# A change to a kernel

A Trainium2 kernel in raw Bass. Each change is traced through the code before it is run; then its result is given, and at the end why.

## The kernel

This version passes the check below. Parts that the changes do not touch are left out, as marked.

~~~python
from contextlib import ExitStack
import numpy as np
import concourse.bass as bass
from concourse import mybir
ALU = mybir.AluOpType
ACT = mybir.ActivationFunctionType
AX = mybir.AxisListType.X
F32 = mybir.dt.float32
BF16 = mybir.dt.bfloat16
U32 = mybir.dt.uint32
T = 64
D = 256
KT = D // 128
# ... lines 14 to 29 left out
PAIRS = NH // 2
# ... lines 31 to 33 left out
NQ = 2 * GROUPS
NE = 18
FF = 176
FH = FF // 2
# ... lines 38 to 50 left out
def k_major(m):
    k, n = m.shape
    return m.reshape(k // 128, 128, n).transpose(1, 0, 2).reshape(128, -1)
def rows(m):
    out = np.zeros((128, m.shape[1]), np.float32)
    out[:m.shape[0]] = m
    return out
# ... lines 58 to 63 left out
def expert_columns(a):
    e, r, i = a.shape
    out = np.zeros((i, e, e, r), np.float32)
    for n in range(e):
        out[:, n, n, :] = a[n].T
    return out.reshape(i, -1)
def column(v):
    return v.reshape(-1, 128).T
def by_head(w):
# ... lines 73 to 81 stand in the diff
    + [(2, "f0_gate", 2048), (2, "f0_up", 2048), (2, "f0_routed", 784), (2, "f0_down", 2048)]
    + [(3, "x1", 1024), (4, "a1", 2048)]
    + [(5, "f1_gate", 280), (5, "f1_lora", 1792)] + [(5, f"f1_experts{n}", 1536) for n in range(4)]
    + [(6, "x2_qx0", 2048), (6, "x2_qx1", 2048), (6, "x2_q0", 2048), (6, "x2_q1", 2048), (6, "x2_k", 2048),
       (6, "x2_v", 2048), (6, "x2_kx", 2048), (6, "x2_vx", 2048)]
    + [(6, f"x2_proj{n}", 2048) for n in range(4)]
# ... lines 88 to 94 stand in the diff
    cat = lambda *p: np.concatenate(p, 1)
    last = int(name[-1]) if name[-1].isdigit() else 0
    half = lambda n, i: k_major(np.ascontiguousarray(a[n][1024 * i:1024 * (i + 1)].T))
    if name == "pre":
        return cat(tr("L0_xattn_Wk"), k_major(cat(a["L0_xattn_Wv"].T, a["L1_xattn_Wkv"])))
# ... lines 100 to 124 left out
    if name.startswith("f1_experts"):
        two = [cat(k_major(a["L1_ffn_gate_up_proj"][e]), a["L1_ffn_down_proj"][e]) for e in (2 * last, 2 * last + 1)]
# ... lines 127 to 148 left out
    if name == "f2_gate":
        return tr("L2_ffn_W_in_base")
    if name == "f2_up":
        return tr("L2_ffn_W_up_base")
    if name == "f2_down":
        return tr("L2_ffn_W_down")
    if name == "x3":
        return cat(*(tr(f"L3_xattn_{w}") for w in ("wq", "wk", "wv", "wo")))
    if name == "a3":
# ... lines 158 to 169 stand in the diff
    r = {"bv0": a["L0_xattn_bv"], "bo0": a["L0_xattn_bo"], "a0_qkv": a["L0_attn_bqkv"], "a0_out": a["L0_attn_bo"],
         "kv1": a["L1_xattn_bkv"], "q1": a["L1_xattn_bq"], "out1": a["L1_xattn_bp"],
         "a1_qkv": by_head(a["L1_attn_b_qkv"][None])[0], "a1_out": a["L1_attn_b_out"],
         "a2_qkv": np.concatenate([a["L2_attn_bq"], for_query_groups(a["L2_attn_bk"]).ravel(),
                                   for_query_groups(a["L2_attn_bv"]).ravel()]),
         "a2_out": a["L2_attn_bo"], "a3_out": a["L3_attn_bo"], "f3_bias": a["L3_ffn_bias"]}
    qkv = [n for n, _ in ROW_BIASES if n.endswith("_qkv")]
    part = lambda n, i: r[n][D * i:D * (i + 1)]
# ... lines 178 to 189 stand in the diff
         "head_ln": np.stack([x2(n) for n in ("qln_w", "qln_b", "kln_w", "kln_b", "qxln_w", "qxln_b",
                                              "kxln_w", "kxln_b")], 1),
         "smooth": column(x2("proj_smooth")),
         "scales": np.broadcast_to(np.array([np.asarray(s).reshape(()) for s in scalars], np.float32), (128, 6)),
         "ln1_w": column(a["L2_ffn_ln1_w"]), "ln2_w": column(a["L2_ffn_ln2_w"]),
         "a3_b": np.concatenate([column(a["L3_attn_" + n]) for n in ("bq", "bk", "bv")], 1),
# ... lines 196 to 203 stand in the diff
             ("heads16", 8), ("heads8", 16), ("neg_half", 1), ("earlier8", 64), ("earlier16", 256),
             ("rope1", 8), ("rope2", 16), ("two_heads", 2), ("dft", 2 * FREQ), ("idft", 2 * T))
def rope_table(angle):
    cos, sin = np.cos(angle), np.sin(angle)
    return np.tile(np.concatenate([cos, cos, -sin, sin], 1), (2, 1))
# ... lines 209 to 228 left out
    return np.concatenate([rows(np.asarray(c[n], np.float32)) for n, _ in CONSTANTS], 1)
# ... lines 230 to 249 left out
def perceiver(nc, io, first=0, last=11):
# ... lines 251 to 255 left out
    pieces = [p for p in PIECES if runs(p[0]) or (p[0] == -1 and sweep)]
    piece_no = {n: k for k, (_, n, _) in enumerate(pieces)}
# ... lines 258 to 261 left out
    with ExitStack() as stack:
        def sb(name, shape, dt=F32):
# ... lines 264 to 271 stand in the diff
                           ("f2_attn_ready", 8, 1), ("x3_factor_ready", 9, 1), ("a3_kv_ready", 10, 1), ("a3_product_ready", 10, 1), ("a3_y_ready", 10, 1)),
# ... lines 273 to 286 left out
            "logits_psum": (("f0_logits_psum", 2, 1), ("f1_logits_psum", 5, 1), ("f3_logits_psum", 11, 1)),
# ... lines 288 to 303 stand in the diff
        }
        shared_by = {name: by for by, signals in shared.items() for name, _, _ in signals}
        def sem(name):
            name = shared_by.get(name, name)
            if name not in sems:
                sems[name] = stack.enter_context(nc.semaphore(name))
            return sems[name]
        def since(name, n):
            for other, s, times in shared[shared_by[name]]:
                if other == name:
                    return n
                if runs(s):
                    n = n + times
# ... lines 317 to 324 left out
        xnT = sb("xnT", [128, KT, 2, T])
# ... lines 326 to 332 left out
        S = sb("S", [128, SK])
# ... lines 334 to 340 left out
        ps = stack.enter_context(nc.psum_tensor("ps", [128, 8, 512], F32))
        psf = ps[:, :, :].rearrange("p b n -> p (b n)")
        def bank(b, n=512, p=128):
            return ps[0:p, b, 0:n]
        def C(name):
            a, w = constant_at[name]
            return consts[:, a:a + w]
        def V(name):
            a, w = column_at[name]
            return cols[:, a:a + w]
# ... lines 351 to 353 left out
        def scratch(a, n, p=128):
            return S[0:p, a:a + n]
        def cut(ap, *dims):
            if len(dims) == 2:
                return ap.rearrange("p (a b) -> p a b", a=dims[0])
            return ap.rearrange("p (a b c) -> p a b c", a=dims[0], b=dims[1])
        def spread(ap, axis, n):
            shape = list(ap.shape)
            return ap.unsqueeze(axis).broadcast_to(shape[:axis] + [n] + shape[axis:])
        late = [n for n, (_, name, _) in enumerate(pieces) if runs(9) and name in F3_LATE]
# ... lines 364 to 370 stand in the diff
            n = piece_no[name]
            if n in late:
                eng.wait_ge(sem("weights_late"), 16 * (late.index(n) + 1))
                return
            eng.wait_ge(sem(f"weights_in{n % NSLOT}"), 16 * (n // NSLOT + 1))
        weights_used = sem("weights_used")
        steps = {"dve": 0, "act": 0, "pool": 0}
        def link(eng, name, ins):
            steps[name] += 1
            ins.then_inc(sem(name + "_step"), 1)
            eng.wait_ge(sem(name + "_step"), steps[name])
# ... lines 382 to 405 left out
        def norm_pool(pool, n):
            k = norm_no[n]
            if k == 0:
                pool.wait_ge(sem("constants_in"), 16)
# ... lines 410 to 416 stand in the diff
            if transposed_no[n] == 0:
# ... lines 418 to 421 left out
            for k in range(KT):
                ins = pe.transpose(ps[:, 7, k * T:(k + 1) * T], src[:, k * 128:(k + 1) * 128], C("ident")[0:T, 0:T])
            ins.then_inc(sem("normT_psum"), 1)
        def norm_scalar(act, n):
            act.wait_ge(sem("normT_psum"), transposed_no[n] + 1)
            act.copy(xnT[:, :, 0, :], cut(bank(7, KT * T), KT, T)).then_inc(sem("normT_ready"), 1)
# ... lines 428 to 433 left out
        def residual_vector(dve, s, product, ready):
            dve.wait_ge(*ready)
            if s in biased:
                dve.wait_ge(sem("x_biased"), biased.index(s) + 1)
            link(dve, "dve", dve.tensor_tensor(x[:, :], x[:, :], product, ALU.add))
# ... lines 439 to 457 left out
        def out_scalar(act, s):
            k = outs.index(s)
            act.wait_ge(sem("attendedT_psum"), k + 1)
            act.copy(attendedT[:, :, :], cut(bank(7, KT * T), KT, T)).then_inc(sem("attendedT_ready"), 1)
# ... lines 462 to 486 left out
        def mha_tensor(pe, s, n, meanwhile=None):
# ... lines 488 to 492 left out
            for k in range(KT):
                of_dims = cut(w[:, 768 * k:768 * k + 768], 3, D)
                for c in range(2):
                    ins = pe.matmul(ps[rows_of(c), 0, :], xnT[:, k, 0, :], of_dims[:, c:3:2 - c, :], start=k == 0, stop=k == KT - 1,
                                    skip_group_check=True)
# ... lines 498 to 509 left out
            for c in range(2):
                pe.wait_ge(sem("mha_keys_ready"), 2 * u + c + 1)
                for half in range(2):
                    part = keys[:, half, mha_part(g, c), :].rearrange("p h t -> p (h t)")
                    ins = pe.matmul(ps[rows_of(half), m_scores_bank[c], 0:g // 2 * T], m_qT[:, half, :], part, start=not masked, stop=True,
                                    skip_group_check=True)
# ... lines 516 to 536 left out
            pe.wait_ge(sem("attended"), outs.index(s) + 1)
            pe.transpose(ps[:, 7, 0:128], m_attended, C("ident")).then_inc(sem("attendedT_psum"), 1)
            project_out(pe, s, w[:, 1536:2048], MHA[s]["piece"])
        def mha_vector(dve, s):
# ... lines 541 to 545 left out
                ins = dve.tensor_tensor(m_qkv, bank(0), R(m["bias"], 128)[:, 0:2 * D], ALU.add)
# ... lines 547 to 562 left out
            dve.tensor_copy(values[0:T, :, 0:d], v[0:T, :, 0, :]).then_inc(sem("untold"), 1)
# ... lines 564 to 566 left out
            dve.tensor_scalar(m_qT, qT, m["scale"], None, ALU.mult).then_inc(sem("untold"), 1)
# ... lines 568 to 626 left out
        def rows_of(c):
            return slice(T * c, T * c + T)
# ... lines 629 to 674 left out
            pe.wait_ge(sem("f0_hidden"), since("f0_hidden", 1))
            for m in range(4):
                pe.transpose(ps[:, 2, 128 * m:128 * m + 128], f0_act[:, 128 * m:128 * m + 128], C("ident"))
            pe.wait_ge(sem("f0_hidden"), since("f0_hidden", 2))
            pe.transpose(ps[:, 3, 0:T], f0_small, C("ident")[0:T, 0:T]).then_inc(sem("f0_hT_psum"), 1)
            pe.wait_ge(sem("f0_hT"), since("f0_hT", 1))
# ... lines 681 to 693 left out
                dve.wait_ge(sem("f0_tanh"), since("f0_tanh", part + 1))
                if part == 0:
                    dve.wait_ge(sem("f0_part_psum"), 2)
                silu_vector(dve, hidden, g, u, sem("f0_hidden"))
# ... lines 698 to 715 left out
            act.activation(f0_act, bank(0), ACT.Tanh, scale=0.5).then_inc(sem("f0_tanh"), 1)
            act.wait_ge(sem("f0_hidden_psum"), since("f0_hidden_psum", 1))
            act.activation(f0_small, ps[0:T, 4, 0:128], ACT.Tanh, scale=0.5).then_inc(sem("f0_tanh"), 1)
            narrow_values(act, 6, 7, 8)
            act.wait_ge(sem("f0_hT_psum"), since("f0_hT_psum", 1))
            act.copy(f0_h, cut(bank(2), 4, 2 * T)).then_inc(sem("f0_hT"), 1)
# ... lines 722 to 737 left out
        def f1_tensor(pe):
# ... lines 739 to 757 left out
            def up(n):
                weights_here(pe, f"f1_experts{n}")
                if n >= 2:
                    pe.wait_ge(sem("f1_hidden"), since("f1_hidden", n - 1))
# ... lines 762 to 769 left out
            def turn(n):
                pe.wait_ge(sem("f1_hidden"), since("f1_hidden", n + 1))
                if n >= 2:
                    pe.wait_ge(sem("f1_hT"), since("f1_hT", n - 1))
                pe.transpose(ps[:, 6 + n % 2, 0:2 * T], f1_act[n % 2], C("ident")).then_inc(sem("f1_hT_psum"), 1)
            def down(n):
                pe.wait_ge(sem("f1_hT"), since("f1_hT", n + 1))
                for i in range(2):
                    e = 2 * n + i
                    pe.matmul(ps[rows_of(i), 1, 128:256], f1_h[:, e, :], f1_down_a[:, 128 * e:128 * e + 128], start=n == 0, stop=n == 3,
                              skip_group_check=True)
                if n >= 2:
                    pe.wait_ge(sem("f1_added"), since("f1_added", n - 1))
# ... lines 783 to 786 left out
                ins.then_inc(sem("f1_expert_psum"), 1)
                pe.wait_ge(sem("f1_expert_psum"), since("f1_expert_psum", n + 1))
# ... lines 789 to 799 left out
            pe.transpose(ps[:, 0, 64:64 + T], f1_down_low, C("ident")[0:T, 0:T]).then_inc(sem("f1_down_lowT_psum"), 1)
            pe.wait_ge(sem("f1_down_lowT_ready"), since("f1_down_lowT_ready", 1))
# ... lines 802 to 824 left out
                dve.wait_ge(sem("f1_expert_psum"), since("f1_expert_psum", n + 1))
# ... lines 826 to 830 left out
                ins.then_inc(sem("f1_added"), 1)
                dve.wait_ge(sem("f1_added"), since("f1_added", n + 1))
            for n in range(4):
                dve.wait_ge(sem("f1_tanh"), since("f1_tanh", n + 1))
                b = bank(2 + n % 2, 256)
                silu_vector(dve, f1_act[n % 2], b[:, 0:128], b[:, 128:256], sem("f1_hidden"))
# ... lines 837 to 839 left out
            dve.wait_ge(sem("f1_expert_psum"), since("f1_expert_psum", 4))
# ... lines 841 to 846 left out
        def f1_scalar(act):
# ... lines 848 to 853 left out
                    act.wait_ge(sem("f1_hT_psum"), since("f1_hT_psum", n - 1))
                act.activation(f1_act[n % 2], bank(2 + n % 2, 128), ACT.Tanh, scale=0.5)\
                   .then_inc(sem("f1_tanh"), 1)
            def copy(n):
                act.wait_ge(sem("f1_hT_psum"), since("f1_hT_psum", n + 1))
                act.copy(f1_h[:, 2 * n:2 * n + 2, :], cut(ps[:, 6 + n % 2, 0:2 * T], 2, T)).then_inc(sem("f1_hT"), 1)
# ... lines 860 to 864 left out
            act.wait_ge(sem("f1_down_lowT_psum"), since("f1_down_lowT_psum", 1))
            act.copy(f1_down_lowT, ps[:, 0, 64:64 + T]).then_inc(sem("f1_down_lowT_ready"), 1)
# ... lines 867 to 878 left out
        def f2_tensor(pe):
# ... lines 880 to 902 left out
            pe.transpose(ps[0:16, 2, 0:T], f2_mod, C("ident")[0:T, 0:T]).then_inc(sem("f2_modT_psum"), 1)
            busy(pe, 2, 3)
            pe.wait_ge(sem("f2_modT_ready"), since("f2_modT_ready", 1))
# ... lines 906 to 911 left out
            pe.wait_ge(sem("f2_hidden"), since("f2_hidden", 1))
            for m in range(4):
                ins = pe.transpose(ps[:, 0, 128 * m:128 * m + 128], f2_act[:, 128 * m:128 * m + 128], C("ident"))
            ins.then_inc(sem("f2_hiddenT_psum"), 1)
            pe.wait_ge(sem("f2_hiddenT"), since("f2_hiddenT", 1))
            weights_here(pe, "f2_down")
            split_down(pe, 6, f2_h, W("f2_down")).then_inc(sem("f2_out_psum"), 1)
            pe.wait_ge(sem("f2_out_psum"), since("f2_out_psum", 1))
            pe.sem_inc(weights_used, 1)
        def f2_vector(dve):
# ... lines 922 to 924 left out
            dve.wait_ge(sem("projected"), outs.index(8) + 1)
# ... lines 926 to 928 left out
            dve.wait_ge(sem("f2_gate_tanh"), since("f2_gate_tanh", 1))
            dve.wait_ge(sem("f2_ups_psum"), since("f2_ups_psum", 1))
            silu_vector(dve, f2_act, f2_g, f2_u, sem("f2_hidden"))
            norm_scale(dve, 8, xn)
            link(dve, "dve", dve.tensor_tensor(x[:, :], x[:, :], xn[:, :], ALU.add))
            residual_vector(dve, 8, bank(6, D, T), (sem("f2_out_psum"), since("f2_out_psum", 1)))
            link(dve, "dve", dve.tensor_tensor(x[:, :], x[:, :], ps[rows_of(1), 6, 0:D], ALU.add))
        def f2_scalar(act):
# ... lines 937 to 946 left out
            act.copy(f2_attnT, src).then_inc(sem("f2_attnT_ready"), 1)
            act.wait_ge(sem("f2_low_psum"), since("f2_low_psum", 1))
            act.activation(f2_mod, ps[0:T, 0, 0:16], ACT.Tanh).then_inc(sem("f2_tanh"), 1)
            act.wait_ge(sem("f2_modT_psum"), since("f2_modT_psum", 1))
            act.copy(f2_modT, ps[0:16, 2, 0:T]).then_inc(sem("f2_modT_ready"), 1)
            act.wait_ge(sem("f2_hidden_psum"), since("f2_hidden_psum", 1))
            act.activation(f2_act, f2_g, ACT.Tanh, scale=0.5).then_inc(sem("f2_gate_tanh"), 1)
            act.wait_ge(sem("f2_hiddenT_psum"), since("f2_hiddenT_psum", 1))
            act.copy(f2_h, cut(bank(0), 4, 2 * T)).then_inc(sem("f2_hiddenT"), 1)
# ... lines 956 to 967 left out
        def a3_tensor(pe):
# ... lines 969 to 1002 left out
            ins.then_inc(sem("a3_out_psum"), 1)
            pe.wait_ge(sem("a3_out_psum"), since("a3_out_psum", 1))
            pe.sem_inc(weights_used, 1)
        def a3_vector(dve):
# ... lines 1007 to 1014 left out
                    ins = dve.tensor_scalar(out, ps[:, 0, (2 * i + k) * T:(2 * i + k + 1) * T], V("a3_b")[:, 2 * i + k:2 * i + k + 1],
                                            None, ALU.add)
# ... lines 1017 to 1023 left out
                            ins = dve.tensor_scalar(out, src, weight, V("conv_b")[:, 2 * i + k:2 * i + k + 1], ALU.mult, ALU.add)
# ... lines 1025 to 1040 left out
                ins = dve.scalar_tensor_tensor(a3_y[:, k, :], a3_kv[:, k, :], V("d_skip")[:, k:k + 1], ps[:, 4, k * T:(k + 1) * T],
                                               ALU.mult, ALU.add)
            link(dve, "dve", ins)
            dve.tensor_tensor(a3_y, a3_y, a3_conv[:, 0, :, :], ALU.mult).then_inc(sem("a3_y_ready"), 1)
            residual_vector(dve, 10, bank(6, D, T), (sem("a3_out_psum"), since("a3_out_psum", 1)))
        def a3_scalar(act):
            norm_scalar(act, 10)
            act.wait_ge(sem("a3_kvN_psum"), since("a3_kvN_psum", 1))
            act.copy(a3_kvN, ps[0:T, 1, 0:D]).then_inc(sem("a3_kvN_ready"), 1)
# ... lines 1050 to 1054 left out
        STAGES[10] = (a3_tensor, a3_vector, a3_scalar, a3_pool)
        f3_s, f3_chosen = scratch(0, 16, T), scratch(16, 16, T)
# ... lines 1057 to 1125 stand in the diff
            link(dve, "dve", dve.tensor_tensor(f3_s, f3_s, R("f3_bias"), ALU.add))
            rank_vector(dve, f3_s, 16, 4, C("earlier16"), f3_greater, f3_equal, f3_chosen)
            link(dve, "dve", dve.tensor_tensor(f3_s, f3_s, f3_chosen, ALU.mult))
            link(dve, "dve", dve.tensor_reduce(f3_sum, f3_s, AX, ALU.add))
            link(dve, "dve", dve.tensor_scalar(f3_sum, f3_sum, 1e-8, None, ALU.max))
            link(dve, "dve", dve.reciprocal(f3_sum, f3_sum))
# ... lines 1132 to 1180 stand in the diff
        sw_kT = cut(scratch(2048, 2 * TWO), KT, TWO)
        sw_features = scratch(2560, 2048, TILE).rearrange("p (r s n) -> p r s n", r=4, s=2)
# ... lines 1183 to 1206 left out
        def sweep_tensor(pe):
# ... lines 1208 to 1290 left out
            last = 2 * (NC - 1)
            keys_T(last, 0, 0, subs(NC - 1), NC // 2 + 1)
            pair_step(last, 0, 0, 0, subs(NC - 1))
            pe.wait_ge(sem("sw_keysT"), last)
# ... lines 1295 to 1297 left out
            pe.wait_ge(sem("sw_keysT"), last + 1)
            pe.wait_ge(sem("sw_v1_used"), last + 1)
# ... lines 1300 to 1303 left out
        def sweep_scalar(act):
            def copy_kT(pair, n):
# ... lines 1306 to 1308 left out
                for o in range(KT):
                    act.activation(sw_kT[:, o, 0:n * TILE], ps[:, sw_keys_bank, TWO * o:TWO * o + n * TILE], ACT.Identity,
                                   bias=V("bk0")[:, o:o + 1]).then_inc(sem("sw_kT"), 1)
# ... lines 1312 to 1315 left out
            def relu(pair, n):
                act.wait_ge(sem("sw_features_psum"), pair + 1)
                if not (isinstance(pair, int) and pair == 0):
                    act.wait_ge(sem("sw_added"), pair)
                src = ps[0:TILE, sw_features_bank:sw_features_bank + 4, :].rearrange("p r (s n) -> p r s n", s=2)
                act.activation(sw_features[:, :, 0:n, :], src[:, :, 0:n, :], ACT.Relu).then_inc(sem("sw_features"), 1)
# ... lines 1322 to 1331 left out
            last = 2 * (NC - 1)
            pair_step(last, subs(NC - 1))
            copy_keysT(last, subs(NC - 1))
            act.wait_ge(sem("sw_added"), last + 1)
            act.copy(sw_sums_copy, cut(bank(sw_sums_bank, 256), KT, 128)).then_inc(sem("sw_sums_copied"), 1)
# ... lines 1337 to 1361 left out
                   .then_inc(sem("untold"), 1)
# ... lines 1363 to 1602 left out
        def x1_vector(dve):
# ... lines 1604 to 1614 left out
            by_pair = cut(x1_step, PAIRS, 2)
# ... lines 1616 to 1631 left out
                    ins.then_inc(sem("untold"), 1)
# ... lines 1633 to 1672 left out
        def x1_scalar(act):
            norm_scalar(act, 3)
            def exp(j, e):
# ... lines 1676 to 1678 left out
                act.activation(x1_probs(j, e).bitcast(mybir.dt.int16), x1_scores_of[j % 2][:, a:a + n], ACT.Exp, scale=x1_row_step[:, j:j + 1],
                               bias=x1_bias[j % 2], accum_out=x1_sum[j % 2][:, e:e + 1]).then_inc(sem("x1_exp"), 1)
# ... lines 1681 to 1731 left out
        def x2_tensor(pe):
# ... lines 1733 to 1735 left out
            def block(i):
                name, which, _ = x2_blocks[i]
# ... lines 1738 to 1740 left out
                for k in range(KT):
                    heads = W(name)[:, 1024 * k:1024 * k + 1024].rearrange("p (j e n) -> p j e n", e=2, n=GD)
                    for e in range(2):
                        ins = pe.matmul(ps[rows_of(e), i, :], x2_in[:, which, k, :], heads[:, :, e, :], start=k == 0, stop=k == KT - 1,
                                        skip_group_check=True)
# ... lines 1746 to 1748 left out
            def turn(i):
                pe.wait_ge(sem("x2_block_normed"), i + 1)
                if i >= 2:
                    pe.wait_ge(sem("x2_heads_ready"), i - 1)
                for h in range(4):
                    ins = pe.transpose(ps[:, 6 + i % 2, 128 * h:128 * h + 128], x2_normed[i % 2][:, h, :], C("ident"))
                ins.then_inc(sem("x2_block_turned"), 1)
# ... lines 1756 to 1827 left out
                pe.transpose(ps[:, 4, 0:128], x2_lanes_top, C("ident")).then_inc(sem("x2_topT_psum"), 1)
# ... lines 1829 to 1924 left out
        def x2_vector(dve):
            norm_twice_vector(dve, 6.5, LN_EPS)
            link(dve, "dve", dve.reciprocal(x2_inv_scale, V("in_scale")))
            scales = V("scales")[:, 0:3]
# ... lines 1929 to 1994 left out
            def scale(g, c, weighed):
# ... lines 1996 to 2022 left out
                dve.tensor_scalar(x2_diag, C("ident"), x2_small[:, 0:1], 128.0, ALU.mult, ALU.mult).then_inc(sem("x2_diag"), 1)
# ... lines 2024 to 2148 left out
        def x2_scalar(act):
# ... lines 2150 to 2154 left out
            def normalise(i):
                act.wait_ge(sem("x2_block_shift"), i - 1)
                act.wait_ge(sem("x2_block_turned"), i - 1)
                for h in range(4):
                    ins = act.activation(x2_normed[i % 2][:, h, :], ps[:, i, 128 * h:128 * h + 128], ACT.Identity,
                                         scale=x2_block_inv[i][:, h:h + 1], bias=x2_block_shift[i][:, h:h + 1])
                ins.then_inc(sem("x2_block_normed"), 1)
            def take_heads(i):
                act.wait_ge(sem("x2_block_turned"), i + 1)
                t = x2_blocks[i][2]
                act.activation(x2_block_heads[i], ps[:, 6 + i % 2, :], ACT.Identity, scale=x2_ln_scale[:, t:t + 1],
                               bias=V("head_ln")[:, 2 * t + 1:2 * t + 2]).then_inc(sem("x2_heads_ready"), 1)
# ... lines 2167 to 2171 left out
                act.activation(x2_v, bank(5), ACT.Copy, scale=V("scales")[:, 3:4]).then_inc(sem("x2_v_ready"), 1)
# ... lines 2173 to 2178 left out
            def core_take():
                act.wait_ge(sem("x2_core_out_psum"), since("x2_core_out_psum", 1))
                by_pair = x2_cat[:, 0:NQ, :].rearrange("p (j e h) t -> p j e (h t)", e=2, h=2)
# ... lines 2182 to 2257 left out
            pool.memset(ctx_and_ones[:, :, D:D + 1], 1.0).then_inc(sem("untold"), 1)
# ... lines 2259 to 2288 left out
        def x3_tensor(pe):
# ... lines 2290 to 2319 left out
            def turn(p):
                pe.wait_ge(sem("x3_exp"), since("x3_exp", p + 1))
                if p >= 2:
                    pe.wait_ge(sem("x3_probsT"), since("x3_probsT", p - 1))
                b = 4 + p % 2
                if p == X3_PAIRS:
                    pe.transpose(ps[0:TILE, b, 0:T], x3_rest[:, 0:TILE], C("ident")[0:T, 0:T])
                    ins = pe.transpose(ps[0:T, b, T:2 * T], x3_rest[:, TILE:TILE + T], C("ident")[0:T, 0:T])
                else:
                    for s in range(SUB):
                        a = CHUNK * p + TILE * s
                        ins = pe.transpose(ps[:, b, 128 * s:128 * s + 128], S[:, a:a + TILE], C("ident"))
                ins.then_inc(sem("x3_probsT_psum"), 1)
# ... lines 2333 to 2357 left out
        def x3_vector(dve):
# ... lines 2359 to 2380 left out
            dve.tensor_tensor(x3_fold, C("ident")[:, 0:T], C("ident")[:, T:128], ALU.add).then_inc(sem("untold"), 1)
# ... lines 2382 to 2411 left out
            residual_vector(dve, 9, bank(6, D, T), (sem("projected"), outs.index(9) + 1))
        def x3_scalar(act):
            norm_scalar(act, 9)
            for n, (out, src) in enumerate(((x3_qT, cut(ps[:, 0, 0:KT * T], KT, T)), (x3_kT, cut(ps[:, 4, 0:KT * T], KT, T)),
                                            (x3_v, bank(5, D, T)))):
                act.wait_ge(sem("x3_qkv_psum"), since("x3_qkv_psum", n + 1))
                act.copy(out, src).then_inc(sem("x3_qkv"), 1)
# ... lines 2419 to 2427 left out
            act.activation(x3_factor, x3_factor, ACT.Exp).then_inc(sem("x3_factor_exp"), 1)
# ... lines 2429 to 2435 left out
        def reload_ctxN(sp):
            if runs(3):
                sp.wait_ge(sem("attended"), outs.index(3) + 1)
# ... lines 2439 to 2441 left out
        def _(sp):
            n_first = min(len(pieces), NSLOT)
            def load(n):
                _, name, w = pieces[n]
                a = piece_from[name]
                sp.dma_start(W(name), io["weights"][:, a:a + w]).then_inc(sem(f"weights_in{n % NSLOT}"), 16)
                if name == "f1_lora":
# ... lines 2449 to 2452 left out
                                x1_turn(sp, j, e)
# ... lines 2454 to 2460 stand in the diff
            def load_late(n):
                _, name, w = pieces[n]
                a = piece_from[name]
                sp.dma_start(W(name), io["weights"][:, a:a + w]).then_inc(sem("weights_late"), 16)
            if sweep:
                a, n_keys = piece_from["pre"], KT * D
                sp.dma_start(W("pre")[:, 0:n_keys], io["weights"][:, a:a + n_keys]).then_inc(sem("key_weights_in"), 16)
                SWEEP_LOADS[0](sp, 0)
                sp.dma_start(W("pre")[:, n_keys:], io["weights"][:, a + n_keys:a + pieces[0][2]]).then_inc(sem("weights_in0"), 16)
# ... lines 2470 to 2494 left out
        def _(pe):
# ... lines 2496 to 2503 left out
        def _(dve):
# ... lines 2505 to 2516 left out
        def _(act):
# ... lines 2518 to 2531 left out
        def _(pool):
# ... lines 2533 to 2549 left out
~~~

## The check

Each version is built for the chip and then run in the instruction-level simulator with its race detector on. The run must end, and the outputs must be finite and agree with the reference within bounds. A version can fail by a data race, a semaphore race, a deadlock, NaN or inf, wrong values, a read of memory that it has not written, or a refusal by the build. The simulator fills memory that was never written with NaN and refuses most reads of bytes that still belong to an earlier tile.

## Change 1, to the kernel above

~~~diff
--- before.py
+++ after.py
@@ -73,9 +73,16 @@
     return w.reshape(-1, NH, 3, HD).transpose(0, 2, 1, 3).reshape(-1, 3 * D)
 def for_query_groups(w):
     return np.repeat(w.reshape(8, 1, 8, -1), 4, axis=1).reshape(D, -1)
-F3_EXPERTS = 2 * (KT * FF + 2 * D)
-F3_GATE = KT * 16 + D
-F3_LATE = [f"f3_experts{n}" for n in range(3, NE // 2)]
+F3_PAIRS = NE // 2
+F3_ORDER = [F3_PAIRS - 1] + list(range(F3_PAIRS - 1))
+F3_COLUMNS = F3_PAIRS * FF
+F3_TILES = -(-F3_COLUMNS // 128)
+F3_UP_WIDTH = 2 * KT * FF
+F3_GATE = KT * 16 + D + FF
+F3_UP = (("f3_up0", 0, 2), ("f3_up1", 2, 4), ("f3_up2", 4, 6), ("f3_up3", 6, F3_PAIRS))
+F3_DOWN = (("f3_down0", 0, 7), ("f3_down1", 7, F3_TILES))
+F3_LATE = ["f3_up3", "f3_down0", "f3_down1"]
+F3_GROUPS = -(-F3_TILES // 4)
 PIECES = (
     [(-1, "pre", 2048), (-1, "pre_features", 512)]
     + [(0, "x0", 1536), (1, "a0", 2048)]
@@ -88,7 +95,8 @@
     + [(7, "a2", 2048), (8, "f2_attn", 2048), (8, "f2_mod", 1056), (8, "f2_gate", 2048), (8, "f2_up", 2048),
        (8, "f2_down", 2048)]
     + [(9, "x3", 2048), (10, "a3", 2048)]
-    + [(11, f"f3_experts{n}", F3_EXPERTS + (F3_GATE if n == 0 else 0)) for n in range(NE // 2)]
+    + [(11, n, F3_UP_WIDTH * (b - a) + (F3_GATE if a == 0 else 0)) for n, a, b in F3_UP]
+    + [(11, n, 2 * D * (b - a)) for n, a, b in F3_DOWN]
 )
 def pack_piece(name, a):
     tr = lambda n: k_major(np.ascontiguousarray(a[n].T))
@@ -158,12 +166,18 @@
         return cat(*(tr(f"L3_attn_{w}") for w in ("Wq", "Wk", "Wv", "Wo")))
     w1 = np.concatenate([a["L3_ffn_routed_w1"], a["L3_ffn_shared_w1"]], 0)
     w2 = np.concatenate([a["L3_ffn_routed_w2"], a["L3_ffn_shared_w2"]], 0)
-    two = [2 * last, 2 * last + 1]
-    halves = [rows(w2[e].reshape(2, FH, D).transpose(1, 0, 2).reshape(FH, 2 * D)) for e in two]
-    experts = cat(k_major(np.concatenate([w1[e] for e in two], 1)), *halves)
-    if last > 0:
-        return experts
-    return cat(experts, tr("L3_ffn_centroids"), rows(np.concatenate([a["L3_ffn_routed_b2"], a["L3_ffn_shared_b2"]], 0)))
+    if name.startswith("f3_up"):
+        _, first, end = F3_UP[last]
+        up = [k_major(np.concatenate([w1[2 * F3_ORDER[m]], w1[2 * F3_ORDER[m] + 1]], 1)) for m in range(first, end)]
+        if first > 0:
+            return cat(*up)
+        b1, b2 = [rows(np.concatenate([a[f"L3_ffn_routed_{b}"], a[f"L3_ffn_shared_{b}"]], 0)) for b in ("b1", "b2")]
+        return cat(*up, tr("L3_ffn_centroids"), b2, b1)
+    _, first, end = F3_DOWN[last]
+    joined = np.zeros((128 * F3_TILES, 2, D), np.float32)
+    for m, pair in enumerate(F3_ORDER):
+        joined[FF * m:FF * m + FF] = w2[2 * pair:2 * pair + 2].transpose(1, 0, 2)
+    return k_major(joined.reshape(128 * F3_TILES, 2 * D)[128 * first:128 * end])
 ROW_BIASES = (("bv0", D), ("bo0", D), ("a0_qkv", 3 * D), ("a0_out", D), ("kv1", 2 * D), ("q1", D), ("out1", D),
               ("a1_qkv", 3 * D), ("a1_out", D), ("a2_qkv", 3 * D), ("a2_out", D), ("a3_out", D), ("f3_bias", 16))
 def pack_row_biases(a):
@@ -178,12 +192,10 @@
     row = lambda i: np.concatenate([np.concatenate([part(n, i), part(n, 2), part(n, 2)]) if n in qkv else r[n] for n, _ in ROW_BIASES])
     return np.ascontiguousarray(np.repeat(np.stack([row(0), row(1)]), T, axis=0))
 COLUMNS = (("bk0", 2), ("bq0", 2), ("ln_w", 2), ("ln_b", 2), ("in_scale", 8), ("head_ln", 8), ("smooth", 32),
-           ("scales", 6), ("ln1_w", 2), ("ln2_w", 2), ("a3_b", 6), ("conv_w", 12), ("conv_b", 4), ("d_skip", 2),
-           ("f3_b1", 36))
+           ("scales", 6), ("ln1_w", 2), ("ln2_w", 2), ("a3_b", 6), ("conv_w", 12), ("conv_b", 4), ("d_skip", 2))
 def pack_columns(a):
     x2 = lambda n: a["L2_xattn_" + n]
     scalars = [x2(n) for n in ("wq_scale", "wk_scale", "wqx_scale", "wv_scale", "proj_in_scale", "proj_w_scale")]
-    b1 = np.concatenate([a["L3_ffn_routed_b1"], a["L3_ffn_shared_b1"]], 0)
     c = {"bk0": column(a["L0_xattn_bk"]), "bq0": column(a["L0_xattn_bq"]),
          "ln_w": column(x2("ln_w")), "ln_b": column(x2("ln_b")),
          "in_scale": np.concatenate([column(x2(n + "_in_scale")) for n in ("qx", "q", "k", "v")], 1),
@@ -196,8 +208,7 @@
          "conv_w": np.concatenate([a[f"L3_attn_conv{n}_w"].reshape(2, 128, 3).transpose(1, 0, 2).reshape(128, 6)
                                    for n in "qk"], 1),
          "conv_b": np.concatenate([column(a[f"L3_attn_conv{n}_b"]) for n in "qk"], 1),
-         "d_skip": column(a["L3_attn_D_skip"]),
-         "f3_b1": rows(b1.reshape(18, 2, FH).transpose(2, 0, 1).reshape(FH, 36))}
+         "d_skip": column(a["L3_attn_D_skip"])}
     return np.ascontiguousarray(np.concatenate([c[n] for n, _ in COLUMNS], 1).astype(np.float32))
 FREQ = T + 1
 CONSTANTS = (("ident", 128), ("mean128", 128), ("tri", T), ("tri_10000", T), ("tri_neg", T),
@@ -264,8 +275,8 @@
             return stack.enter_context(nc.sbuf_tensor(name, shape, dt))
         sems = {}
         shared = {
-            "hiddenT_psum": (("f0_hT_psum", 2, 1), ("f1_hT_psum", 5, 4), ("f2_hiddenT_psum", 8, 1), ("f3_hT_psum", 11, NE // 2)),
-            "hiddenT": (("f0_hT", 2, 1), ("f1_hT", 5, 4), ("f2_hiddenT", 8, 1), ("f3_relu", 11, NE // 2)),
+            "hiddenT_psum": (("f0_hT_psum", 2, 1), ("f1_hT_psum", 5, 4), ("f2_hiddenT_psum", 8, 1), ("f3_hT_psum", 11, F3_GROUPS)),
+            "hiddenT": (("f0_hT", 2, 1), ("f1_hT", 5, 4), ("f2_hiddenT", 8, 1), ("f3_hT", 11, F3_GROUPS)),
             "once_psum": (("f2_ups_psum", 8, 1), ("f2_attnT_psum", 8, 1), ("a3_filter_psum", 10, 1), ("a3_kvN_psum", 10, 1),
                           ("a3_spectrum_psum", 10, 1), ("a3_long_psum", 10, 1)),
             "once_ready": (("x2_core_shifted", 6, 1), ("x2_core_probs", 6, 1),
@@ -288,16 +299,16 @@
             "logits_shifted": (("f0_shifted", 2, 1), ("f1_shifted", 5, 1)),
             "logits_exp": (("f0_router_exp", 2, 1), ("f1_router_exp", 5, 1), ("f3_exp", 11, 1)),
             "hidden_psum": (("f0_hidden_psum", 2, 1), ("f1_gates_psum", 5, 4), ("f2_hidden_psum", 8, 1),
-                            ("f3_hidden_psum", 11, NE // 2)),
-            "gates_tanh": (("f0_tanh", 2, 2), ("f1_tanh", 5, 4), ("f2_gate_tanh", 8, 1)),
-            "hidden": (("f0_hidden", 2, 2), ("f1_hidden", 5, 4), ("f2_hidden", 8, 1), ("f3_copied", 11, NE // 2)),
-            "expert_psum": (("f1_expert_psum", 5, 4), ("f3_expert_psum", 11, NE // 2)),
-            "expert_added": (("f1_added", 5, 4), ("f3_added", 11, NE // 2)),
+                            ("f3_hidden_psum", 11, F3_PAIRS)),
+            "gates_tanh": (("f0_tanh", 2, 2), ("f1_tanh", 5, 4), ("f2_gate_tanh", 8, 1), ("f3_first", 11, 1)),
+            "hidden": (("f0_hidden", 2, 2), ("f1_hidden", 5, 4), ("f2_hidden", 8, 1), ("f3_gated", 11, F3_PAIRS - 1)),
+            "expert_psum": (("f1_expert_psum", 5, 4),),
+            "expert_added": (("f1_added", 5, 4),),
             "out_psum": (("f0_out_psum", 2, 1), ("f1_lora_psum", 5, 1), ("x2_out_psum", 6, 1), ("f2_out_psum", 8, 1),
-                         ("a3_out_psum", 10, 1), ("f3_bias_psum", 11, 1)),
+                         ("a3_out_psum", 10, 1), ("f3_out_psum", 11, 1)),
             "low_psum": (("f1_low_psum", 5, 1), ("f2_low_psum", 8, 1)),
-            "narrowT_psum": (("f1_down_lowT_psum", 5, 1), ("f2_modT_psum", 8, 1), ("f3_gatesT_psum", 11, 1)),
-            "narrowT_ready": (("f1_down_lowT_ready", 5, 1), ("f2_modT_ready", 8, 1), ("f3_gatesT_ready", 11, 1)),
+            "narrowT_psum": (("f1_down_lowT_psum", 5, 1), ("f2_modT_psum", 8, 1)),
+            "narrowT_ready": (("f1_down_lowT_ready", 5, 1), ("f2_modT_ready", 8, 1)),
             "x2_heads_psum": (("x2_const_psum", 6, 2), ("x2_core_psum", 6, 1), ("x2_coreT_psum", 6, 1), ("x2_core_out_psum", 6, 1)),
             "x2_heads_step": (("x2_const_ready", 6, 2), ("x2_v_ready", 6, 1), ("x2_core_exp", 6, 1), ("x2_coreT", 6, 1),
                               ("x2_core_done", 6, 1)),
@@ -364,7 +375,7 @@
         def W(name):
             n = piece_no[name]
             if n in late:
-                a = pieces[n][2] * late.index(n)
+                a = sum(pieces[i][2] for i in late[:late.index(n)])
                 return keysT[:, :, :].rearrange("p k n -> p (k n)")[:, a:a + pieces[n][2]]
             return ring[:, n % NSLOT, 0:pieces[n][2]]
         def weights_here(eng, name):
@@ -410,7 +421,7 @@
             pool.wait_ge(sem("var_ready"), k + 1)
             pool.tensor_tensor(rstd[:, :], var_eps[:, :], C("neg_half")[0:T, :], ALU.pow).then_inc(sem("rstd_ready"), 1)
         BUSY_NORM = {1: (9, 4), 2: (9, 4), 3: (10, 3), 4: (9, 3), 5: (8, 4), 6.5: (9, 3), 7: (9, 4), 8.5: (9, 4), 9: (9, 3),
-                     10: (4, 1), 11: (9, 3)}
+                     10: (4, 1), 11: (2, 5)}
         BUSY_OUT = {0: (8, 3), 1: (2, 5), 3: (3, 5), 4: (2, 5), 7: (2, 5), 9: (2, 5)}
         BUSY_MHA = {1: (3, 4, 4), 4: (7, 4, 4), 7: (7, 5, 6), 8: (2, 4, 4)}
         def norm_tensor(pe, n, src=xn):
@@ -1057,69 +1068,70 @@
         f3_sum = scratch(32, 1, T)
         f3_gates, f3_gatesT = scratch(36, NE, T), scratch(64, T, NE)
         f3_greater, f3_equal = cut(scratch(128, 256, T), 16, 16), cut(scratch(384, 256, T), 16, 16)
-        f3_hidden = [scratch(640 + FF * i, FF) for i in range(2)]
-        f3_h = [scratch(1024 + 4 * T * i, 4 * T, FH).rearrange("p (i e t) -> p i e t", i=2, e=2) for i in range(2)]
-        f3_pair_gates = scratch(1600, NE // 2)
-        f3_sums, f3_upper = scratch(1616, D), scratch(1872, D, T)
-        f3_out = lambda n: ps[:, (5, 7, 0)[n % 3], 0:D]
+        f3_pair_gates = scratch(1600, F3_PAIRS)
+        f3_hidden = scratch(2700, F3_COLUMNS)
+        f3_hT = cut(scratch(4300, 128 * F3_TILES), F3_TILES, 128)
+        f3_tiles = lambda q: range(4 * q, min(4 * q + 4, F3_TILES))
+        f3_rows = lambda j: min(128, F3_COLUMNS - 128 * j)
+        f3_bank = lambda m: ps[:, m // 2, 256 * (m % 2):256 * (m % 2) + FF]
+        f3_with = lambda m: min(m // 2 * 2 + 2, F3_PAIRS)
         def f3_tensor(pe):
+            weights_here(pe, "f3_up0")
+            w = W("f3_up0")[:, 2 * F3_UP_WIDTH:]
+            b2, b1 = w[0:NE, KT * 16:KT * 16 + D], w[0:NE, KT * 16 + D:KT * 16 + D + FF]
+            for m, pair in enumerate(F3_ORDER):
+                for c in range(2):
+                    e = 2 * pair + c
+                    pe.matmul(f3_bank(m)[rows_of(c), :], C("ident")[0:NE, e:e + 1].broadcast_to([NE, T]), b1, start=m % 2 == 0, stop=False,
+                              skip_group_check=True)
             norm_tensor(pe, 11)
             normT_here(pe, 11)
-            weights_here(pe, "f3_experts0")
-            w = W("f3_experts0")[:, F3_EXPERTS:]
             for k in range(KT):
-                ins = pe.matmul(ps[0:T, 0, 0:16], xnT[:, k, 0, :], w[:, 16 * k:16 * k + 16], start=k == 0, stop=k == KT - 1)
+                ins = pe.matmul(ps[0:T, 7, D:D + 16], xnT[:, k, 0, :], w[:, 16 * k:16 * k + 16], start=k == 0, stop=k == KT - 1)
             ins.then_inc(sem("f3_logits_psum"), 1)
-            def hidden(n):
-                weights_here(pe, f"f3_experts{n}")
-                if n >= 2:
-                    pe.wait_ge(sem("f3_copied"), since("f3_copied", n - 1))
-                for k in range(KT):
-                    for e in range(2):
-                        a = 2 * FF * k + FF * e
-                        ins = pe.matmul(ps[T * e:T * e + T, 1 + n % 2, 0:FF], xnT[:, k, 0, :], W(f"f3_experts{n}")[:, a:a + FF],
-                                        start=k == 0, stop=k == KT - 1, skip_group_check=True)
-                ins.then_inc(sem("f3_hidden_psum"), 1)
-            def turn(n):
-                pe.wait_ge(sem("f3_copied"), since("f3_copied", n + 1))
-                if n >= 2:
-                    pe.wait_ge(sem("f3_relu"), since("f3_relu", n - 1))
-                for i in range(2):
-                    ins = pe.transpose(ps[0:FH, 3 + n % 2, 128 * i:128 * i + 128], f3_hidden[n % 2][:, FH * i:FH * i + FH], C("ident"))
+            for name, first, end in F3_UP:
+                weights_here(pe, name)
+                for m in range(first, end):
+                    for k in range(KT):
+                        for c in range(2):
+                            a = F3_UP_WIDTH * (m - first) + 2 * FF * k + FF * c
+                            ins = pe.matmul(f3_bank(m)[rows_of(c), :], xnT[:, k, 0, :], W(name)[:, a:a + FF], start=False, stop=k == KT - 1,
+                                            skip_group_check=True)
+                    ins.then_inc(sem("f3_hidden_psum"), 1)
+            def turn(q):
+                if q == 0:
+                    pe.wait_ge(sem("f3_first"), since("f3_first", 1))
+                pe.wait_ge(sem("f3_gated"), since("f3_gated", min(-(-512 * (q + 1) // FF), F3_PAIRS) - 1))
+                if q >= 2:
+                    pe.wait_ge(sem("f3_hT"), since("f3_hT", q - 1))
+                b = (5, 7)[q % 2]
+                for j in f3_tiles(q):
+                    n = f3_rows(j)
+                    ins = pe.transpose(ps[0:n, b, 128 * (j % 4):128 * (j % 4) + 128], f3_hidden[:, 128 * j:128 * j + n], C("ident"))
+                if q == F3_GROUPS - 1:
+                    pe.wait_ge(sem("f3_gates_ready"), 1)
+                    ins = pe.transpose(ps[0:NE, b, 448:512], f3_gates, C("ident")[0:T, 0:T])
                 ins.then_inc(sem("f3_hT_psum"), 1)
-            def output(n):
-                pe.wait_ge(sem("f3_relu"), since("f3_relu", n + 1))
-                if n >= 3:
-                    pe.wait_ge(sem("f3_added"), since("f3_added", n - 2))
-                for i in range(2):
-                    for e in range(2):
-                        a = 4 * FF + D * (2 * e + i)
-                        ins = pe.matmul(f3_out(n)[T * e:T * e + T, :], f3_h[n % 2][:, i, e, :], W(f"f3_experts{n}")[0:FH, a:a + D],
-                                        start=i == 0, stop=i == 1, skip_group_check=True)
-                ins.then_inc(sem("f3_expert_psum"), 1)
-            hidden(0)
-            hidden(1)
+            def output(q):
+                pe.wait_ge(sem("f3_hT"), since("f3_hT", q + 1))
+                for j in f3_tiles(q):
+                    name, first = [(name, first) for name, first, end in F3_DOWN if first <= j < end][0]
+                    if j == first:
+                        weights_here(pe, name)
+                    n = f3_rows(j)
+                    for c in range(2):
+                        a = 2 * D * (j - first) + D * c
+                        pe.matmul(ps[rows_of(c), 6, 0:D], f3_hT[0:n, j, T * c:T * c + T], W(name)[0:n, a:a + D], start=j == 0,
+                                  stop=c == 1 and j == F3_TILES - 1, skip_group_check=True)
             turn(0)
-            for n in range(NE // 2):
-                if n + 2 < NE // 2:
-                    hidden(n + 2)
-                if n + 1 < NE // 2:
-                    turn(n + 1)
-                output(n)
-                if n == 2:
-                    pe.wait_ge(sem("f3_gates_ready"), 1)
-                    pe.transpose(ps[0:NE, 6, D:D + T], f3_gates, C("ident")[0:T, 0:T]).then_inc(sem("f3_gatesT_psum"), 1)
-                if n == 3:
-                    pe.wait_ge(sem("f3_gatesT_ready"), since("f3_gatesT_ready", 1))
-                    pe.matmul(bank(6, D, T), f3_gatesT, w[0:NE, 32:288], start=True, stop=True).then_inc(sem("f3_bias_psum"), 1)
+            for q in range(F3_GROUPS):
+                if q + 1 < F3_GROUPS:
+                    turn(q + 1)
+                output(q)
+            pe.matmul(bank(6, D, T), f3_gatesT, b2, start=False, stop=True, skip_group_check=True).then_inc(sem("f3_out_psum"), 1)
         def f3_vector(dve):
             norm_vector(dve, 11)
             dve.memset(f3_gates[:, 16:NE], 1.0).then_inc(sem("f3_ones"), 1)
-            def copy(n):
-                dve.wait_ge(sem("f3_hidden_psum"), since("f3_hidden_psum", n + 1))
-                dve.tensor_copy(f3_hidden[n % 2], ps[:, 1 + n % 2, 0:FF]).then_inc(sem("f3_copied"), 1)
-            copy(0)
-            copy(1)
             dve.wait_ge(sem("f3_exp"), since("f3_exp", 1))
             link(dve, "dve", dve.tensor_scalar(f3_s, f3_s, 1.0, None, ALU.add))
             link(dve, "dve", dve.reciprocal(f3_s, f3_s))
@@ -1132,49 +1144,31 @@
             dve.wait_ge(sem("f3_ones"), 1)
             dve.tensor_scalar(f3_gates[:, 0:16], f3_s, f3_sum, None, ALU.mult).then_inc(sem("f3_gates_ready"), 1)
             dve.wait_ge(sem("f3_gates_ready"), 1)
-            by_pair = cut(f3_gates, NE // 2, 2)
-            for e in range(2):
-                link(dve, "dve", dve.tensor_copy(f3_pair_gates[T * e:T * e + T, :], by_pair[:, :, e]))
+            by_pair = cut(f3_gates, F3_PAIRS, 2)
+            for c in range(2):
+                link(dve, "dve", dve.tensor_copy(f3_pair_gates[rows_of(c), :], by_pair[:, :, c]))
+            dve.wait_ge(sem("f3_first"), since("f3_first", 1))
+            for m in range(1, F3_PAIRS):
+                pair = F3_ORDER[m]
+                dve.wait_ge(sem("f3_hidden_psum"), since("f3_hidden_psum", f3_with(m)))
+                dve.tensor_scalar(f3_hidden[:, FF * m:FF * m + FF], f3_bank(m), 0.0, f3_pair_gates[:, pair:pair + 1], ALU.max, ALU.mult)\
+                   .then_inc(sem("f3_gated"), 1)
             link(dve, "dve", dve.tensor_tensor(x[:, :], x[:, :], xn[:, :], ALU.add))
-            for n in range(NE // 2):
-                if n == NE // 2 - 1:
-                    residual_vector(dve, 11, bank(6, D, T), (sem("f3_bias_psum"), since("f3_bias_psum", 1)))
-                dve.wait_ge(sem("f3_expert_psum"), since("f3_expert_psum", n + 1))
-                if n == 0:
-                    ins = dve.tensor_scalar(f3_sums, f3_out(n), f3_pair_gates[:, 0:1], None, ALU.mult)
-                else:
-                    ins = dve.scalar_tensor_tensor(f3_sums, f3_out(n), f3_pair_gates[:, n:n + 1], f3_sums, ALU.mult, ALU.add)
-                ins.then_inc(sem("f3_added"), 1)
-                dve.wait_ge(sem("f3_added"), since("f3_added", n + 1))
-            link(dve, "dve", dve.tensor_copy(f3_upper, f3_sums[T:128, :]))
-            link(dve, "dve", dve.tensor_tensor(x[:, :], x[:, :], f3_sums[0:T, :], ALU.add))
-            link(dve, "dve", dve.tensor_tensor(x[:, :], x[:, :], f3_upper, ALU.add))
+            residual_vector(dve, 11, bank(6, D, T), (sem("f3_out_psum"), since("f3_out_psum", 1)))
+            link(dve, "dve", dve.tensor_tensor(x[:, :], x[:, :], ps[rows_of(1), 6, 0:D], ALU.add))
         def f3_scalar(act):
             norm_scalar(act, 11)
             act.wait_ge(sem("f3_logits_psum"), since("f3_logits_psum", 1))
-            act.activation(f3_s, ps[0:T, 0, 0:16], ACT.Exp, scale=-1.0).then_inc(sem("f3_exp"), 1)
-            def relu(n):
-                act.wait_ge(sem("f3_hT_psum"), since("f3_hT_psum", n + 1))
-                if n >= 2:
-                    act.wait_ge(sem("f3_expert_psum"), since("f3_expert_psum", n - 1))
-                for i in range(2):
-                    for e in range(2):
-                        k = 4 * n + 2 * e + i
-                        ins = act.activation(f3_h[n % 2][:, i, e, :], ps[0:FH, 3 + n % 2, 128 * i + T * e:128 * i + T * e + T], ACT.Relu,
-                                             bias=V("f3_b1")[0:FH, k:k + 1])
-                ins.then_inc(sem("f3_relu"), 1)
-            def copy(n):
-                act.wait_ge(sem("f3_hidden_psum"), since("f3_hidden_psum", n + 1))
-                act.wait_ge(sem("f3_copied"), since("f3_copied", n))
-                act.wait_ge(sem("f3_hT_psum"), since("f3_hT_psum", n - 1))
-                act.copy(f3_hidden[n % 2], ps[:, 1 + n % 2, 0:FF]).then_inc(sem("f3_copied"), 1)
-            for n in range(NE // 2):
-                relu(n)
-                if n == 3:
-                    act.wait_ge(sem("f3_gatesT_psum"), since("f3_gatesT_psum", 1))
-                    act.copy(f3_gatesT, ps[0:NE, 6, D:D + T]).then_inc(sem("f3_gatesT_ready"), 1)
-                if n + 2 < NE // 2:
-                    copy(n + 2)
+            act.activation(f3_s, ps[0:T, 7, D:D + 16], ACT.Exp, scale=-1.0).then_inc(sem("f3_exp"), 1)
+            act.wait_ge(sem("f3_hidden_psum"), since("f3_hidden_psum", f3_with(0)))
+            act.activation(f3_hidden[:, 0:FF], f3_bank(0), ACT.Relu).then_inc(sem("f3_first"), 1)
+            for q in range(F3_GROUPS):
+                act.wait_ge(sem("f3_hT_psum"), since("f3_hT_psum", q + 1))
+                b, tiles = (5, 7)[q % 2], f3_tiles(q)
+                if q == F3_GROUPS - 1:
+                    act.copy(f3_gatesT, ps[0:NE, b, 448:512]).then_inc(sem("untold"), 1)
+                n = f3_rows(tiles[-1])
+                act.copy(f3_hT[0:n, tiles[0]:tiles[-1] + 1, :], cut(ps[0:n, b, 0:128 * len(tiles)], len(tiles), 128)).then_inc(sem("f3_hT"), 1)
         STAGES[11] = (f3_tensor, f3_vector, f3_scalar, lambda pool: norm_pool(pool, 11))
         ds = bass.ds
         sw_ctxT = [cut(scratch(1024 * i, 1024), KT, CHUNK) for i in range(2)]
@@ -2454,7 +2448,7 @@
                     reload_ctxT(sp)
                 if name == "x2_vx":
                     reload_ctxN(sp)
-                if late and name == "f3_experts1":
+                if late and name == "f3_up1":
                     sp.wait_ge(sem("x3_scores_psum"), since("x3_scores_psum", X3_PAIRS + 1))
                     for k in late:
                         load_late(k)
~~~

### Trace

Step 1. The hunks in order.
- Constants: F3_PAIRS = 9, F3_ORDER = [8,0,…,7], F3_COLUMNS = 9·176 = 1584, F3_TILES = 13, F3_UP_WIDTH = 704, F3_GATE = 32+256+176 = 464, F3_GROUPS = 4. New pieces are f3_up0..3 and f3_down0..1.
- PIECES and pack_piece: new layouts for up, centroids, b2, b1 and joined down.
- COLUMNS loses f3_b1.
- `shared`: new counts, f3_first, f3_gated, f3_hT and f3_out_psum; f3 leaves expert_psum, expert_added and narrowT.
- `W`: late offsets become a sum.
- BUSY_NORM[11] goes from (9, 3) to (2, 5).
- f3 body: scratch at 2700 and 4300, PSUM banks 0–7, PE, DVE and ACT code.
- SP: the late loads trigger on f3_up1.

Step 2. Does each piece's packing match its index? f3_up0 is 2·704+464 = 1872 columns. Each pair is k_major of a (256, 352) matrix, so block k starts at 352k and expert c at 176c, which is `a = F3_UP_WIDTH * (m - first) + 2 * FF * k + FF * c`. The tail at 1408 holds centroids 0:32, b2 32:288, b1 288:464, as `return cat(*up, tr("L3_ffn_centroids"), b2, b1)` orders it. For down, joined row 176m+i holds row i of both experts, columns 256c; tile j sits at 512(j−first). Names end in 0..3 and 0..1, so `last` indexes F3_UP and F3_DOWN properly. The layouts agree.

Step 3. Do the late pieces fit keysT? Widths are 2112, 3584 and 3072, together 8768. The former six were 6·1728 = 10368, so the area shrinks. Offsets are 0, 2112, 5696. The ring keeps three f3 pieces (1872, 1408, 1408), all below 2048. How the ring's width is computed is in lines left out.

Step 4. Are late arrivals awaited? PE waits weights_late at 16 for f3_up3, 32 for down0 (j = 0), 48 for down1 (j = 7). The three loads share a semaphore. The Trainium skill's DMA page warns that two DMAs in flight on one semaphore can fill each other's counts. `load_late` and the form `16 * (late.index(n) + 1)` are unaltered and were already used with six loads in the passing version, so the check's model met this pattern; the risk is not enlarged by fewer loads. The trigger is still at the second f3 ring piece, behind the x3_scores_psum wait that frees keysT.

Step 5. Do the early bias matmuls accumulate properly? For m = 0, c = 0, start=True clears bank 0 in quadrants 0–1; c = 1 clears quadrants 2–3. m = 1 uses columns 256:432 with start=False, finding clear bits, so it overwrites. m = 8 starts bank 4 alone. The PSUM page of the Trainium skill gives this very idiom: only the first matmul in the bank × quadrant has first_mm, with disjoint columns. The later up matmuls use start=False and add. The stationary operand is one ident column repeated by `broadcast_to([NE, T])`, K = 18, so each output row is b1[e]. Step 0 along the free dimension is a plain element step.

Step 6. Can anything disturb banks 0–4 between bias and up? The old filler (9, 3) would suit a reading of (count, bank), and bank 3 would then be overwritten; the new (2, 5) moves it to bank 5. `busy` itself is not printed. Logits use bank 7 columns 256:272, and normT bank 7 columns 0:128. Logits follow `normT_here`, which stands for ACT's copy being finished. Nothing printed touches banks 0–4.

Step 7. Do the bias matmuls collide with stage 10 readers? They now precede norm_tensor. Printed a3 reads are DVE on bank 0, ACT on bank 1, DVE on bank 4 before a3_y_ready. The bank 4 read is followed by `link` and then the a3_y_ready increment; PE's output projection consumes a3_y, and PE closes stage 10 with `pe.wait_ge(sem("a3_out_psum"), ...)`. The residual reads only bank 6. Where PE waits a3_y_ready is in lines left out; the data flow needs it, and the bank 0 and 1 reads feed that product.

Step 8. Hidden reads. f3_with gives 2,2,4,4,6,6,8,8,9, so a reader waits until both pairs in its bank are written. ACT reads m = 0 in bank 0 and DVE m = 1 in bank 0: could those collide? DVE executes `dve.wait_ge(sem("f3_first"), ...)` before m = 1, which orders them.

Step 9. turn(q) counts. q = 0: ceil(512/176) = 3, minus 1 = 2 gated, covering columns to 528 ≥ 512. q = 1: 5, to 1056 ≥ 1024. q = 2: 8, to 1584. q = 3: min(12, 9)−1 = 8. f3_gated is raised 8 times, matching `shared`. Pair m = 0 comes from f3_first, waited at q = 0.

Step 10. Transposes. Groups 0, 2 use bank 5 and 1, 3 bank 7. q = 2 waits f3_hT 1, q = 3 waits 2, so ACT has finished the older read. q = 1 overwrites the logits: ACT's exp raises f3_exp, DVE waits it before any gating, and PE waits the gating. Last group: tile 12, n = 48, columns 0:128, and gates at 448:512 on 18 partitions, after f3_gates_ready. No overlap.

Step 11. ACT copies. For q = 3, gatesT goes first with only untold, then f3_hT on the next ACT instruction. Is gatesT ready for the final matmul? PE waits f3_hT 4 in output(3); ScalarE is strict FIFO in the skill, and the existing `normalise` likewise signals four activations by the last one. Each hT row read, 0:n, was written: 128 rows for tiles 0–11, 48 for tile 12.

Step 12. Output. j = 0 starts both halves of bank 6; the rest add; b2 adds to rows 0–63 with start=False through gatesT. f3_out_psum is raised once, then residual and the upper half are added by one SBUF and one PSUM input. Bank 6's stage 10 residual read precedes norm 11. Gating after relu equals gating after down; pair 8 has gate 1, so ACT's plain Relu is correct.

Step 13. Operands and addresses. `tensor_scalar` with immediate 0.0 then a [128,1] fp32 scalar is legal on a PSUM source. f3_pair_gates is written by two linked copies first. Scratch runs 2700–4284 and 4300–5964; 1600–1609 and below do not meet it. SK is not printed; printed uses reach 4608 at least.

Step 14. Deadlock? PE issues all nine ups before any turn; ACT then serves f3_first, DVE gates, ACT copies. turn(q+1) precedes output(q); of f3_hT it needs at most q, which ACT raises without PE's output. No removed semaphore keeps a waiter: f3_copied, f3_added, f3_relu and f3_bias_psum are gone with their waits. Each shared semaphore now has one raising engine: gates_tanh ACT, hidden DVE, hiddenT ACT.

Step 15. Weighing. No fault followed from a step. The riskiest new access is the bias held in banks 0–4 across the norm, closed by the start flags in `start=m % 2 == 0` and by the filler's move to (2, 5). The unseen remainder includes `busy`, SK, the ring width and a3's PE waits. The forecast is a pass.

Verdict before the run: it passes the check (chance of passing: 87 in 100).

### Result

The version passed the check. It also gave the right result on a Trainium2 chip.

## Why change 1 passed

A near version failed with a data race:

~~~text
PsumBankConflict: PSUM bank conflict (core 0): DVE READ(ps) and the earlier Activation READ(ps) both use PSUM bank 0, partitions 0-31, and nothing orders them: the earlier instruction is Activation instruction #578 and engine DVE is only synchronized with Activation instructions through #577.
Prior Instruction I-8011 : ACT Activation wait:S[hidden_psum]>=8 out=[dt.float32@S_set+2700:[[6272, 128], [1, 176]]] in=[dt.float32@ps_set:[[4096, 128], [1, 176]], 0, 1, 0] func=ActivationFunctionType.Relu  update:S[gates_tanh]++1
[cut]
~~~

From that version to this one:

~~~diff
--- before.py
+++ after.py
@@ -1148,4 +1148,5 @@
             for c in range(2):
                 link(dve, "dve", dve.tensor_copy(f3_pair_gates[rows_of(c), :], by_pair[:, :, c]))
+            dve.wait_ge(sem("f3_first"), since("f3_first", 1))
             for m in range(1, F3_PAIRS):
                 pair = F3_ORDER[m]
~~~

The easiest place to break is PSUM bank 0. `f3_bank` puts pairs m = 0 and m = 1 there, at columns 0:176 and 256:432. ACT reads m = 0 with `act.activation(f3_hidden[:, 0:FF], f3_bank(0), ACT.Relu)`, and DVE reads m = 1. Both need only two raises of `f3_hidden_psum`, since `f3_with(0)` and `f3_with(1)` are 2, so that semaphore orders each after the matmuls but not one after the other.

The deciding rule is on the skill's PSUM page: two engines may not access one bank × quadrant together, read against read and disjoint columns included. The line that meets it is `dve.wait_ge(sem("f3_first"), since("f3_first", 1))`, placed before the gating loop.

The near version differs only by lacking this line. Its message names ACT's Relu into S+2700, waiting `hidden_psum` >= 8 (1 + 4 + 1 from earlier stages, plus 2) and raising `gates_tanh`. The DVE read is likely the m = 1 `tensor_scalar`; the instruction is cut. DVE knew ACT only through #577, likely the `f3_exp` activation. PE's own wait for `f3_first` in `turn(0)` does not hold DVE. In stage 11 banks 1 to 4 are read by DVE alone, so one wait suffices.

The trace in hindsight. The forecast was right. Step 8 decided it: it asked whether ACT on m = 0 and DVE on m = 1 could meet in bank 0, and closed that with the `f3_first` wait, which the near run confirms is necessary. Step 15 nevertheless ranked the biases held in banks 0 to 4 as riskiest, ahead of this pair. Steps 6, 7 and 13 leaned on left-out lines: `busy`, a3's PE waits and SK. Step 11 relied on ACT's queue order for gatesT. The pass settles these doubts for the checker, and the chip run gave the right result.

To carry over. When work on slices packed two to a PSUM bank is split between ACT and DVE, check that something orders the two engines' reads of each shared bank, beyond the common wait on the matmul.
